# A change to a kernel

A Trainium2 kernel in raw Bass. Each change is traced through the code before it is run; then its result is given, and at the end why.

## The inputs

From the reference program:

~~~python
kernel_name = 'mk_xattn_ffn_d1_seqx_r8_f024b9'
~~~

The reference program's inputs, by name, type and shape:

~~~text
x: float32 [8, 256, 256]
ctx_512: float32 [8, 64, 64]
L0_xattn_Wq: float32 [256, 256]
L0_xattn_Wkv_expand: float32 [512, 64]
L0_xattn_Wout: float32 [256, 256]
L0_ffn_w1: float32 [1024, 256]
L0_ffn_g1: float32 [256]
L0_ffn_w2: float32 [1024, 256]
L0_ffn_g2: float32 [256]
L0_ffn_w3: float32 [256, 1024]
L0_ffn_g3: float32 [1024]
~~~

## The kernel

This version passes the check below. Parts that the changes do not touch are left out, as marked.

~~~python
import concourse.bass as bass
from concourse import mybir
from contextlib import ExitStack
fp32 = mybir.dt.float32
bf16 = mybir.dt.bfloat16
i16 = mybir.dt.int16
ALU = mybir.AluOpType
ACT = mybir.ActivationFunctionType
AX = mybir.AxisListType
P = 128
ROUND = 1.5 * 2.0 ** 23
INT_BIAS = 0x4080
MASKED = -1.0e36
CLIP = 1e-4
def need(engine, semaphore, value):
    if isinstance(value, int) and value <= 0:
        return
    engine.wait_ge(semaphore, value)
def build_program(nc, x_d, xT_d, ctxT_d, wqT_d, wkvT_d, woutT_d, w1T_d, g1_d, w2T_d, g2_d, w3T_d, g3_d, out_d):
    B, S, D = x_d.shape
    L, _, _, SK = ctxT_d.shape
    H = g3_d.shape[0]
    NH = 16
    HD = D // NH
    TB = S // P
    DC = D // P
    HC = H // P
    HPC = NH // DC
    PR = HPC // 2
    BD = TB * D
    NT = B * TB
    WN = H * D // P
    BLK = WN // P
    stack = ExitStack()
    with stack:
        def sb(name, shape, dt=fp32):
            return stack.enter_context(nc.sbuf_tensor(name, shape, dt))
        def bank(name, columns=512):
            return stack.enter_context(nc.psum_tensor(name, [P, columns], fp32))
        def sem(name):
            return stack.enter_context(nc.semaphore(name))
        x_sb = sb("x_sb", [P, NT * D])
        xT = sb("xT", [P, B, DC, S])
        w_in = sb("w_in", [P, 3 * WN])
        g12 = sb("g12", [P, 2, D])
        g3b = sb("g3b", [P, H])
        ident = sb("ident", [P, P])
# ... lines 48 to 65 left out
        neg_half = sb("neg_half", [P, NT])
# ... lines 67 to 83 left out
        w_ath = sb("w_ath", [P, 3])
        w_down = sb("w_down", [P, 1])
        wT = sb("wT", [P, 3 * WN], bf16)
        wide = bank("wide", 2048)
        bank4, bank5, bank6, bank7 = bank("bank4"), bank("bank5"), bank("bank6"), bank("bank7")
        halves = (bank6, bank7)
        down_banks, hT_banks = (bank4, bank7), (bank5, bank6)
# ... lines 91 to 104 left out
        pT_done, pT_ready, pv_done, rT_done, rT_ready, attnT_ready = map(sem, (
            "pT_done", "pT_ready", "pv_done", "rT_done", "rT_ready", "attnT_ready"))
# ... lines 107 to 109 left out
        ln_in, ln_out, ath_steps, ath_ready = map(sem, ("ln_in", "ln_out", "ath_steps", "ath_ready"))
        tanh_ready, tern_ready = sem("tanh_ready"), sem("tern_ready")
        AHEAD = 6
        def from_(b, first):
            return not isinstance(b, int) or b >= first
        def late(b):
            return isinstance(b, int) and AHEAD <= b < B
# ... lines 117 to 126 left out
        rms_eps = sb("rms_eps", [P, 1])
# ... lines 128 to 133 left out
        dq_x = sb("dq_x", [P, B * TB * 2])
        root_x = sb("root_x", [P, B * TB * 2])
        round_c = sb("round_c", [P, 2])
# ... lines 137 to 141 left out
        sum_sq = sb("sum_sq", [P, 2])
        c_h = sb("c_h", [P, 2, H])
        c_max = sb("c_max", [P, 2])
        r_h = sb("r_h", [P, 2])
        ms_h = sb("ms_h", [P, 2])
        bound_x = sb("bound_x", [P, B * TB * 2])
        bound_h = sb("bound_h", [P, 2])
        m_h = sb("m_h", [P, 2])
        rm_h = sb("rm_h", [P, 2])
        qs_h = sb("qs_h", [P, 2])
        dq_h = sb("dq_h", [P, 2])
        q_h = sb("q_h", [P, 2, H])
        hT = sb("hT", [P, 2, HC, P], bf16)
        y = sb("y", [P, 2, D])
        b_bn, b_stats, xc_ready, u_ready, b_ve, b_a, u_max_ready = map(sem, (
            "b_bn", "b_stats", "xc_ready", "u_ready", "b_ve", "b_a", "u_max_ready"))
        fbb_ready, mx_ready, rmx_ready, qsx_ready, dqx_ready, rootx_ready, boundx_ready = map(sem, (
            "fbb_ready", "mx_ready", "rmx_ready", "qsx_ready", "dqx_ready", "rootx_ready", "boundx_ready"))
        qx_ready, xT_done, xqT_ready = map(sem, ("qx_ready", "xT_done", "xqT_ready"))
        up1_done, up2_done, gate_ready, hh_ready, sq_ready, c_ready, cm_ready = map(sem, (
            "up1_done", "up2_done", "gate_ready", "hh_ready", "sq_ready", "c_ready", "cm_ready"))
        bound_ready, w_down_ready, ms_ready, r_ready, mh_ready, rmh_ready, qsh_ready, dqh_ready = map(sem, (
            "bound_ready", "w_down_ready", "ms_ready", "r_ready", "mh_ready", "rmh_ready", "qsh_ready", "dqh_ready"))
        qh_ready, hT_done, hT_ready, down_done, y_ready = map(sem, (
            "qh_ready", "hT_done", "hT_ready", "down_done", "y_ready"))
        stored = (sem("stored_even"), sem("stored_odd"))
        last_c_ready = sem("last_c_ready")
        def low_half(ap):
            return ap.bitcast(bf16).rearrange("p (n two) -> p n two", two=2)[:, :, 0]
        def schedule(engine, slot):
            for T in range(1, 3 * TB):
                slot(T, T % TB, T // TB)
            with engine.Fori(3, B - 2) as j:
                for t in range(TB):
                    slot(TB * j + t, t, j)
            for T in range(NT - 2 * TB, NT + 3):
                slot(T, T % TB, T // TB)
        def live_tile(T):
            return not isinstance(T, int) or 0 <= T < NT
        def last_tile(T):
            return isinstance(T, int) and T == NT - 1
        def tile_cols(b, t, n=D):
            return bass.ds(b * BD + t * D, n)
        with nc.Block() as block:
            @block.sync
            def _(sp):
                def load_x(b0, n):
                    return sp.dma_start(
                        x_sb[:, b0 * BD:(b0 + n) * BD].rearrange("p (n d) -> p n d", d=D),
                        x_d[b0:b0 + n].rearrange("b (t p) d -> p (b t) d", p=P))
                def load_xT(b0, n):
                    return sp.dma_start(xT[:, b0:b0 + n, :, :], xT_d[:, b0:b0 + n, :, :])
                load_xT(0, 1).then_inc(xT0_in, 16)
                sp.dma_start(ctxT[:], ctxT_d).then_inc(ctx_ld, 16)
                load_x(0, 1).then_inc(x0_in, 16)
                def load_w(i, w):
                    sp.dma_start(w_in[:, i * WN:(i + 1) * WN], w).then_inc(w_ld[i], 16)
                load_x(1, 2).then_inc(x12_in, 16)
                load_xT(1, 2).then_inc(xT12_in, 16)
                load_x(3, B - 3).then_inc(x_in, 16)
                for i, w in enumerate((w1T_d, w2T_d, w3T_d)):
                    load_w(i, w)
                sp.dma_start(woutT[:], woutT_d).then_inc(wout_ld, 16)
                load_xT(3, B - 3).then_inc(xT_in, 16)
                sp.dma_start(g12[:, 0, :], g1_d.partition_broadcast(P)).then_inc(g_ld, 16)
                sp.dma_start(g12[:, 1, :], g2_d.partition_broadcast(P)).then_inc(g_ld, 16)
                sp.dma_start(g3b[:], g3_d.partition_broadcast(P)).then_inc(g_ld, 16)
                def store(T, t):
                    need(sp, y_ready, T + 1)
                    sp.dma_start(out_d.rearrange("b s d -> (b s) d")[bass.ds(T * P, P), :],
                                 y[:, t, :]).then_inc(stored[t], 16)
                with sp.Fori(0, B) as j:
                    for t in range(TB):
                        store(TB * j + t, t)
                for t in range(TB):
                    sp.wait_ge(stored[t], 16 * B)
            @block.gpsimd
            def _(pool):
# ... lines 220 to 230 left out
                g.memset(round_c[:, 0:1], ROUND + INT_BIAS)
                g.memset(round_c[:, 1:2], -float(INT_BIAS))
                g.memset(ones[:], 1.0).then_inc(const_set, 1)
                pool.wait_ge(ones_set, 4)
                g.affine_select(out=ident[:], in_=ident[:], compare_op=ALU.is_equal, fill=0.0, base=0,
                                pattern=[[-1, P]], channel_multiplier=1).then_inc(ident_set, 1)
                g.affine_select(out=mask_h[:], in_=mask_h[:], compare_op=ALU.is_ge, fill=MASKED, base=0,
# ... lines 238 to 293 left out
                def log_branch():
# ... lines 295 to 299 left out
                    step(g.tensor_tensor(out=diff, in0=log, in1=diff, op=ALU.add))
                    g.tensor_scalar(w_ath[:], diff, 0.5 / 127, None, ALU.mult).then_inc(ath_ready, 1)
                    pool.wait_ge(ath_ready, 1)
                    g.tensor_scalar(w_down[:], w_ath[:, 2:3], CLIP / 127, None, ALU.mult).then_inc(w_down_ready, 1)
                def half_sums(b):
                    need(pool, sums_ready, b)
                    for t in range(TB):
                        need(pool, probs_ready, 2 * b + t + 1)
                        e = probs[:, t, :].rearrange("p (n h k) -> p n h k", h=2, k=SK // 2)
                        last = g.tensor_tensor(out=half_sum[:, t, :, :], in0=e[:, :, 0, :], in1=e[:, :, 1, :],
                                               op=ALU.add)
                    last.then_inc(half_ready, 1)
# ... lines 312 to 322 left out
                def token_scale(b):
                    need(pool, rmx_ready, b + 1)
                    need(pool, fbb_ready, b + 1)
                    need(pool, qx_ready, 2 * b)
                    for t in range(TB):
                        last = g.tensor_scalar(qs_x[:, t, :], rm_x[:, t, :], 127.0, fb_bound[:, t:t + 1], ALU.mult, ALU.min)
                    last.then_inc(qsx_ready, 1)
                def scaled(b):
                    need(pool, xc_ready, b + 1)
                    need(pool, qx_ready, 2 * b)
                    for t in range(TB):
                        last = g.tensor_tensor(out=u[:, t, :, :],
                                               in0=xc[:, t, :].unsqueeze(1).to_broadcast([P, 2, D]),
                                               in1=g12[:], op=ALU.mult)
                    last.then_inc(u_ready, 1)
                def iteration(j):
                    if from_(j, 3):
                        token_scale(j - 3)
                    if from_(j, 1):
                        values(j)
                    if from_(j, 2):
                        factor(j - 2)
                    if live(j + 2):
                        keys(j + 2)
                    if from_(j, 2):
                        scaled(j - 2)
                    if live(j + 1):
                        half_sums(j + 1)
                def gained(T, t):
                    need(pool, hh_ready, T + 1)
                    g.tensor_tensor(out=c_h[:, t, :], in0=hh[:, t, :], in1=g3b[:], op=ALU.mult).then_inc(c_ready, 1)
                def scales(T, t, b):
                    now, before = slice(t, t + 1), slice(1 - t, 2 - t)
                    if live_tile(T - 1):
                        need(pool, cm_ready, T)
                        need(pool, bound_ready, T)
                    if live_tile(T):
                        need(pool, sq_ready, T + 1)
                        g.tensor_tensor(out=ms_h[:, now], in0=sum_sq[:, now], in1=rms_eps[:],
                                        op=ALU.add).then_inc(ms_ready, 1)
                    if live_tile(T - 1):
                        g.tensor_scalar(m_h[:, before], c_max[:, before], bound_h[:, before], 127.0, ALU.mult,
                                        ALU.max).then_inc(mh_ready, 1)
                    if live_tile(T):
                        need(pool, ms_ready, T + 1)
                        g.tensor_tensor(out=r_h[:, now], in0=ms_h[:, now], in1=neg_half[:, 0:1],
                                        op=ALU.pow).then_inc(r_ready, 1)
                    if live_tile(T - 1):
                        need(pool, mh_ready, T)
                        need(pool, y_ready, T - 2)
                        g.tensor_tensor(out=dq_h[:, before], in0=m_h[:, before], in1=w_down[:],
                                        op=ALU.mult).then_inc(dqh_ready, 1)
                    if live_tile(T):
                        need(pool, r_ready, T + 1)
                        need(pool, boundx_ready, b + 1)
                        g.tensor_tensor(out=bound_h[:, now], in0=r_h[:, now], in1=bound_x[:, bass.ds(2 * T + 1, 1)],
                                        op=ALU.mult).then_inc(bound_ready, 1)
                def slot(T, t, b):
                    if live_tile(T) and not last_tile(T):
                        gained(T, t)
                    if t == 0 and late(b + AHEAD):
                        factor(b + AHEAD)
                        scaled(b + AHEAD)
                    scales(T, t, b)
                    if t == 1 and late(b + AHEAD):
                        token_scale(b + AHEAD)
                half_sums(0)
# ... lines 390 to 404 left out
                scaled(5)
                token_scale(5)
                slot(0, 0, 0)
                schedule(pool, slot)
            @block.tensor
            def _(pe):
                def transpose(out, in_, n=P):
                    return nc.tensor.matmul(out, in_, ident[0:n, 0:n], is_transpose=True, start=True, stop=True)
# ... lines 413 to 501 left out
                def transposed(bank_, q, n):
                    return nc.tensor.matmul(bank_[:].bitcast(bf16)[:, n * P:(n + 1) * P], low_half(q), ident_h[:],
                                            is_transpose=True, start=True, stop=True)
                def tokens_T(b, bank_):
                    need(pe, xqT_ready, b)
                    for t in range(TB):
                        need(pe, qx_ready, 2 * b + t + 1)
                        for w in range(2):
                            for c in range(DC):
                                last = transposed(bank_, q_x[:, t, w, c * P:(c + 1) * P], (t * 2 + w) * DC + c)
                    last.then_inc(xT_done, 1)
# ... lines 513 to 516 left out
                def iteration(j):
                    if live(j + 1):
                        scores(j + 1)
                    if j == 0:
                        pe.wait_ge(v_set, 2)
                    probs_T(j, 0)
                    if j == 0:
                        values_of(6, bank5)
                    if from_(j, 3):
                        need(pe, rT_ready, j)
                        tokens_T(j - 3, bank5)
                    if from_(j, 1):
                        project(j - 1)
                    probs_T(j, 1)
                    if j == 0:
                        pe.wait_ge(v_set, 4)
                    if j == 1:
                        weight_sum()
                        pe.wait_ge(ws_ready, 1)
                    if from_(j, 3):
                        need(pe, xqT_ready, j - 2)
                    if live(j + 2):
                        query(j + 2)
                    weigh(j)
                    recip_T(j)
# ... lines 542 to 548 left out
                def xqT_cols(T, n):
                    return xqT[:].rearrange("p t n k -> p (t n k)")[:, bass.ds((T * 2 * DC + n) * P, P)]
                def up(T, t, b, w):
                    if w == 0:
                        need(pe, xqT_ready, b + 1)
                        need(pe, gate_ready, T)
                    else:
                        need(pe, hh_ready, T)
                    w_cols = wT[:, w * WN:(w + 1) * WN].rearrange("p (c h) -> p c h", c=DC)
                    for n in range(H // 512):
                        for c in range(DC):
                            last = nc.tensor.matmul(wide[:, (w * 2 + n) * 512:(w * 2 + n + 1) * 512],
                                                    xqT_cols(T, w * DC + c), w_cols[:, c, n * 512:(n + 1) * 512],
                                                    start=(c == 0), stop=(c == DC - 1))
                    last.then_inc((up1_done, up2_done)[w], 1)
                def hidden_T(T, t):
                    need(pe, qh_ready, T + 1)
                    need(pe, hT_ready, T - 1)
                    for n in range(HC):
                        last = transposed(hT_banks[t], q_h[:, t, n * P:(n + 1) * P], n)
                    last.then_inc(hT_done, 1)
                def down(T, t):
                    need(pe, hT_ready, T + 1)
                    if isinstance(T, int) and T in (1, 3):
                        pe.wait_ge(xqT_ready, AHEAD + 1 + T // 2)
                    need(pe, y_ready, T - 1)
                    w_cols = wT[:, 2 * WN:3 * WN].rearrange("p (n d) -> p n d", d=D)
                    for n in range(HC):
                        last = nc.tensor.matmul(down_banks[t][:, 0:D], hT[:, t, n, :], w_cols[:, n, :],
                                                start=(n == 0), stop=(n == HC - 1))
                    last.then_inc(down_done, 1)
                def slot(T, t, b):
                    if live_tile(T + 1):
                        up(T + 1, 1 - t, b + t, 1)
                    if live_tile(T + 2):
                        up(T + 2, t, b + 1, 0)
                    if live_tile(T - 2):
                        down(T - 2, t)
                    if live_tile(T - 1):
                        hidden_T(T - 1, 1 - t)
                    if t == 0 and late(b + AHEAD - 1) and b > 0:
                        need(pe, y_ready, 2 * (b - 1))
                        tokens_T(b + AHEAD - 1, bank7)
                need(pe, shifted, 2 * B)
                up(0, 0, 0, 0)
                up(0, 0, 0, 1)
# ... lines 595 to 601 left out
                slot(0, 0, 0)
                project(7)
                tokens_T(5, bank7)
                need(pe, bank4_free, B)
                schedule(pe, slot)
            @block.scalar
            def _(act):
                a = nc.scalar
# ... lines 610 to 618 left out
                def recip_widen(b):
                    need(act, recip_ready, b + 1)
                    a.copy(recip_w[:].rearrange("p t (n d) -> p (t n) d", d=HD),
                           recip[:].rearrange("p t n -> p (t n)").unsqueeze(2).to_broadcast(
                               [P, TB * NH, HD])).then_inc(recip_wide, 1)
                def recip_T_copy(b):
                    need(act, rT_done, b + 1)
                    a.copy(recipT[:].rearrange("p c s -> p (c s)"), bank5[:]).then_inc(rT_ready, 1)
# ... lines 627 to 655 left out
                def quantise(b):
                    need(act, u_ready, b + 1)
                    need(act, qsx_ready, b + 1)
                    need(act, xT_done, b)
                    for t in range(TB):
                        for w in range(2):
                            last = a.activation(q_x[:, t, w, :], u[:, t, w, :], ACT.Identity,
                                                scale=qs_x[:, t, w:w + 1], bias=round_c[:, 0:1])
                        last.then_inc(qx_ready, 1)
                def tokens_T_copy(b, bank_):
                    need(act, xT_done, b + 1)
                    n = TB * 2 * DC * P
                    a.activation(xqT[:].rearrange("p t n k -> p (t n k)")[:, bass.ds(b * n, n)], bank_[:].bitcast(i16),
                                 ACT.Identity, bias=round_c[:, 1:2]).then_inc(xqT_ready, 1)
                def iteration(j):
                    if from_(j, 2):
                        recip_T_copy(j - 1)
                    if from_(j, 3):
                        quantise(j - 3)
                    recip_widen(j)
                    probs_T_copy(j, 0)
                    if from_(j, 3):
                        tokens_T_copy(j - 3, bank5)
                    if live(j + 1):
                        exponentials(j + 1, 0)
                    probs_T_copy(j, 1)
                    if live(j + 1):
                        exponentials(j + 1, 1)
                    if live(j + 2):
                        query_copy(j + 2)
# ... lines 686 to 714 left out
                def square(T, t, b):
                    need(act, hh_ready, T + 1)
                    need(act, rootx_ready, b + 1)
                    a.activation(sq_junk[:, t, :], hh[:, t, :], ACT.Square, scale=root_x[:, bass.ds(2 * T + 1, 1)],
                                 accum_out=sum_sq[:, t:t + 1]).then_inc(sq_ready, 1)
                def hidden_T_copy(T, t):
                    need(act, hT_done, T + 1)
                    a.activation(hT[:, t, :, :].rearrange("p n k -> p (n k)"), hT_banks[t][:].bitcast(i16), ACT.Identity,
                                 bias=round_c[:, 1:2]).then_inc(hT_ready, 1)
                def slot(T, t, b):
                    if live_tile(T + 1):
                        silu(T + 1, 1 - t, b + t)
                    if live_tile(T):
                        square(T, t, b)
                    if t == 0 and late(b + AHEAD - 1) and b > 0:
                        quantise(b + AHEAD - 1)
                    if t == 1 and late(b + AHEAD - 1) and b > 0:
                        tokens_T_copy(b + AHEAD - 1, bank7)
                    if live_tile(T - 2):
                        hidden_T_copy(T - 2, t)
                recip_T_copy(5)
                quantise(3)
                recip_widen(6)
# ... lines 738 to 751 left out
                square(0, 0, 0)
                quantise(5)
                tokens_T_copy(5, bank7)
                schedule(act, slot)
            @block.vector
            def _(dve):
                v = nc.vector
# ... lines 759 to 791 left out
                def residual(b):
                    need(dve, wo_done, b + 1)
                    cols = bass.ds(b * BD, BD)
                    v.tensor_tensor(x_sb[:, cols], bank4[:], x_sb[:, cols], ALU.add).then_inc(bank4_free, 1)
                def ternary(i):
                    need(dve, tanh_ready, i + 1)
                    v.tensor_scalar(wT[:, i * WN:(i + 1) * WN], w_in[:, i * WN:(i + 1) * WN], ROUND, ROUND, ALU.add,
                                    ALU.subtract).then_inc(tern_ready, 1)
                dve.wait_ge(ident_set, 1)
                v.tensor_copy(ident_h[:], ident[:]).then_inc(cast_set, 1)
                dve.wait_ge(const_set, 3)
                v.tensor_reduce(out=half_of[:], in_=head_of[:].rearrange("p (r h) -> p h r", h=2), op=ALU.add,
                                axis=AX.X).then_inc(half_of_set, 1)
                dve.wait_ge(wq_summed, 1)
# ... lines 806 to 820 left out
                def measure_sum(b):
                    for t in range(TB):
                        v.bn_stats(fb_bn[:, t, :], x_sb[:, tile_cols(b, t)]).then_inc(b_bn, 1)
                    need(dve, b_bn, 2 * b + 2)
                def aggregate_sum(b):
                    for t in range(TB):
                        last = v.bn_aggr(fb_mv[:, t, :], fb_bn[:, t, :])
                    last.then_inc(b_stats, 1)
# ... lines 829 to 834 left out
                def token_max(b):
                    need(dve, u_ready, b + 1)
                    v.tensor_reduce(out=u_max[:, bass.ds(b * 2 * TB, 2 * TB)].rearrange("p (t w) -> p t w", w=2), in_=u[:],
                                    op=ALU.max, axis=AX.X, apply_absolute_value=True).then_inc(u_max_ready, 1)
# ... lines 839 to 843 left out
                def dequant(b, n):
                    dve.wait_ge(u_max_ready, b + n)
                    dve.wait_ge(b_a, b + n)
                    tiles, cols = slice(b * TB, (b + n) * TB), slice(b * 2 * TB, (b + n) * 2 * TB)
                    v.tensor_tensor(m_x[:, tiles, :], u_max[:, cols].rearrange("p (t w) -> p t w", w=2),
                                    fb_a[:, tiles].unsqueeze(2).to_broadcast([P, n * TB, 2]), ALU.mult).then_inc(mx_ready, n)
                    dve.wait_ge(mx_ready, b + n)
                    v.scalar_tensor_tensor(out=dq_x[:, cols].rearrange("p (t w) -> p t w", w=2), in0=m_x[:, tiles, :],
                                           scalar=CLIP, in1=w_ath[:, 0:2].unsqueeze(1).to_broadcast([P, n * TB, 2]),
                                           op0=ALU.max, op1=ALU.mult).then_inc(dqx_ready, n)
                    dve.wait_ge(dqx_ready, b + n)
                    v.tensor_scalar(root_x[:, cols], dq_x[:, cols], float(H) ** -0.5, None,
                                    ALU.mult).then_inc(rootx_ready, n)
                    v.tensor_scalar(bound_x[:, cols], dq_x[:, cols], 127 / CLIP, None,
                                    ALU.mult).then_inc(boundx_ready, n)
                def iteration(j):
                    front = from_(j, 2)
                    sums(j)
                    if from_(j, 1):
                        divide(j - 1)
                    maximum(j + 1, 0)
                    maximum(j + 1, 1)
                    shift(j + 1, 0)
                    if from_(j, 1):
                        residual(j - 1)
                        need(dve, bank4_free, j)
                    shift(j + 1, 1)
                    if isinstance(j, int) and j == B - 2:
                        divide(j)
                    if from_(j, 1):
                        measure_sum(j - 1)
                    if front:
                        token_max(j - 2)
                    elif from_(j, 1):
                        need(dve, b_bn, 2)
                    if from_(j, 1):
                        aggregate_sum(j - 1)
                        centre(j - 1)
                    if front:
                        token_recip(j - 2)
# ... lines 884 to 909 left out
                iteration(4)
                ternary(2)
                iteration(5)
                dve.wait_ge(ath_ready, 1)
                dequant(0, 4)
                iteration(6)
                def gated(T, t):
                    need(dve, gate_ready, T + 1)
                    need(dve, up2_done, T + 1)
                    v.tensor_tensor(hh[:, t, :], gate[:, t, :], wide[:, H:2 * H], ALU.mult).then_inc(hh_ready, 1)
                def gained(T, t):
                    need(dve, hh_ready, T + 1)
                    v.tensor_tensor(c_h[:, t, :], hh[:, t, :], g3b[:], ALU.mult).then_inc(last_c_ready, 1)
                def quantise_hidden(T, t):
                    need(dve, qsh_ready, T + 1)
                    need(dve, hT_done, T - 1)
                    v.tensor_scalar(q_h[:, t, :], c_h[:, t, :], qs_h[:, t:t + 1], ROUND + INT_BIAS, ALU.mult,
                                    ALU.add).then_inc(qh_ready, 1)
                def hidden_max(T, t):
                    if last_tile(T):
                        dve.wait_ge(last_c_ready, 1)
                    else:
                        need(dve, c_ready, T + 1)
                    v.tensor_reduce(out=c_max[:, t:t + 1], in_=c_h[:, t, :], op=ALU.max, axis=AX.X,
                                    apply_absolute_value=True).then_inc(cm_ready, 1)
                def hidden_recip(T, t):
                    need(dve, cm_ready, T + 1)
                    v.reciprocal(rm_h[:, t:t + 1], c_max[:, t:t + 1]).then_inc(rmh_ready, 1)
                def hidden_scale(T, t):
                    one = slice(t, t + 1)
                    need(dve, rmh_ready, T + 1)
                    need(dve, bound_ready, T + 1)
                    v.tensor_scalar(qs_h[:, one], rm_h[:, one], 127.0, bound_h[:, one], ALU.mult, ALU.min).then_inc(qsh_ready, 1)
                def finish(T, t, b):
                    need(dve, down_done, T + 1)
                    need(dve, dqh_ready, T + 1)
                    need(dve, stored[t], 16 * b)
                    v.scalar_tensor_tensor(out=y[:, t, :], in0=down_banks[t][:, 0:D], scalar=dq_h[:, t:t + 1],
                                           in1=x_sb[:, bass.ds(T * D, D)], op0=ALU.mult,
                                           op1=ALU.add).then_inc(y_ready, 1)
                def slot(T, t, b):
                    front, measured = t == 1 and late(b + AHEAD), t == 0 and late(b + AHEAD) and T > 0
                    a = b + AHEAD
                    if live_tile(T) and not (isinstance(T, int) and T == 0):
                        gated(T, t)
                    if last_tile(T):
                        gained(T, t)
                    if live_tile(T - 1):
                        hidden_max(T - 1, 1 - t)
                    if front:
                        token_max(a)
                        token_recip(a)
                    if measured:
                        measure_sum(a)
                    if live_tile(T - 3):
                        finish(T - 3, 1 - t, b - 2 + t)
                    if measured:
                        aggregate_sum(a)
                    if measured:
                        centre(a)
                    if live_tile(T - 1):
                        hidden_recip(T - 1, 1 - t)
                    if live_tile(T - 1):
                        hidden_scale(T - 1, 1 - t)
                        quantise_hidden(T - 1, 1 - t)
                    if front:
                        dequant(a, 1)
                sums(7)
# ... lines 978 to 988 left out
                slot(0, 0, 0)
                residual(7)
                need(dve, bank4_free, 8)
                schedule(dve, slot)
def _layouts(x, ctx, wq, wkv, wout, w1, g1, w2, g2, w3, g3):
    import numpy as np
    def chunks(w):
        return w.T.reshape(w.shape[1] // P, P, w.shape[0]).transpose(1, 0, 2)
    def by_pair(w):
        return w.reshape(*w.shape[:-1], 4, 2, 32).swapaxes(-2, -3).reshape(w.shape)
    D = x.shape[2]
# ... lines 1000 to 1011 left out
_INS = ["x", "ctx_512", "L0_xattn_Wq", "L0_xattn_Wkv_expand", "L0_xattn_Wout", "L0_ffn_w1", "L0_ffn_g1",
        "L0_ffn_w2", "L0_ffn_g2", "L0_ffn_w3", "L0_ffn_g3"]
def kernel(**inputs):
# ... lines 1015 to 1019 left out
    for name, a in _layouts(*(np.asarray(inputs[name]) for name in _INS)).items():
        a = np.ascontiguousarray(a)
        arrays[f"in_{name}"] = a
        args.append(nc.dram_tensor(f"in_{name}", a.shape, mybir.dt.from_np(a.dtype), kind="ExternalInput").ap())
    out = nc.dram_tensor("out", inputs["x"].shape, fp32, kind="ExternalOutput").ap()
# ... lines 1025 to 1028 left out
~~~

## The check

Each version is built for the chip and then run in the instruction-level simulator with its race detector on. The run must end, and the outputs must be finite and agree with the reference within bounds. A version can fail by a data race, a semaphore race, a deadlock, NaN or inf, wrong values, a read of memory that it has not written, or a refusal by the build. The simulator fills memory that was never written with NaN and refuses most reads of bytes that still belong to an earlier tile. The race detector takes semaphore waits and drains, with what follows from them, as order. Queue order serves between TensorE's matmuls and transposes, except in the row-tile case below; on another engine it does not order a compute instruction's write after an earlier compute instruction's read, whatever the distance. It also counts as data races, when nothing orders them, two engines on one PSUM bank and 32-partition quadrant, reads included; two matmuls from different row tiles of one tiling mode into one bank and quadrant; and two Pool instructions in which different Q7 cores both read or both write the same 16 partitions, the cores being counted from each operand's start partition. A wait on an engine's compute instruction covers its earlier compute instructions. Most reads of SBUF or PSUM bytes last written under another tensor's name are refused, padding included.

## Change 1, to the kernel above

~~~diff
--- before.py
+++ after.py
@@ -3,6 +3,7 @@
 from contextlib import ExitStack
 fp32 = mybir.dt.float32
 bf16 = mybir.dt.bfloat16
+fp16 = mybir.dt.float16
 i16 = mybir.dt.int16
 ALU = mybir.AluOpType
 ACT = mybir.ActivationFunctionType
@@ -10,6 +11,7 @@
 P = 128
 ROUND = 1.5 * 2.0 ** 23
 INT_BIAS = 0x4080
+HALF_ROUND = 1536.0
 MASKED = -1.0e36
 CLIP = 1e-4
 def need(engine, semaphore, value):
@@ -144,14 +146,20 @@
         c_max = sb("c_max", [P, 2])
         r_h = sb("r_h", [P, 2])
         ms_h = sb("ms_h", [P, 2])
-        bound_x = sb("bound_x", [P, B * TB * 2])
-        bound_h = sb("bound_h", [P, 2])
-        m_h = sb("m_h", [P, 2])
+        bound_x = sb("bound_x", [P, NT, 2])
+        bound_h = sb("bound_h", [P, 2, 2])
+        w_least = sb("w_least", [P, 1])
         rm_h = sb("rm_h", [P, 2])
         qs_h = sb("qs_h", [P, 2])
-        dq_h = sb("dq_h", [P, 2])
-        q_h = sb("q_h", [P, 2, H])
-        hT = sb("hT", [P, 2, HC, P], bf16)
+        dq_h = sb("dq_h", [P, 4])
+        q_h = sb("q_h", [P, 2, H], fp16)
+        hT = sb("hT", [P, 2, HC, P], fp16)
+        w3 = sb("w3", [P, WN], fp16)
+        w3_sum = sb("w3_sum", [1, D], fp16)
+        ones_h = sb("ones_h", [P, 1], fp16)
+        minus_h = sb("minus_h", [1, P], fp16)
+        ident_q = sb("ident_q", [P, P], fp16)
+        half_c = sb("half_c", [P, 1])
         y = sb("y", [P, 2, D])
         b_bn, b_stats, xc_ready, u_ready, b_ve, b_a, u_max_ready = map(sem, (
             "b_bn", "b_stats", "xc_ready", "u_ready", "b_ve", "b_a", "u_max_ready"))
@@ -160,26 +168,27 @@
         qx_ready, xT_done, xqT_ready = map(sem, ("qx_ready", "xT_done", "xqT_ready"))
         up1_done, up2_done, gate_ready, hh_ready, sq_ready, c_ready, cm_ready = map(sem, (
             "up1_done", "up2_done", "gate_ready", "hh_ready", "sq_ready", "c_ready", "cm_ready"))
-        bound_ready, w_down_ready, ms_ready, r_ready, mh_ready, rmh_ready, qsh_ready, dqh_ready = map(sem, (
-            "bound_ready", "w_down_ready", "ms_ready", "r_ready", "mh_ready", "rmh_ready", "qsh_ready", "dqh_ready"))
+        bound_ready, w_down_ready, ms_ready, r_ready, rmh_ready, qsh_ready, dqh_ready = map(sem, (
+            "bound_ready", "w_down_ready", "ms_ready", "r_ready", "rmh_ready", "qsh_ready", "dqh_ready"))
         qh_ready, hT_done, hT_ready, down_done, y_ready = map(sem, (
             "qh_ready", "hT_done", "hT_ready", "down_done", "y_ready"))
         stored = (sem("stored_even"), sem("stored_odd"))
         last_c_ready = sem("last_c_ready")
+        hT_in = (sem("hT_in_even"), sem("hT_in_odd"))
+        w3_summed, w3_set, lastT_done, lastT_set = map(sem, (
+            "w3_summed", "w3_set", "lastT_done", "lastT_set"))
+        consts_h, ident_q_set, lastT_set2 = sem("consts_h"), sem("ident_q_set"), sem("lastT_set2")
         def low_half(ap):
             return ap.bitcast(bf16).rearrange("p (n two) -> p n two", two=2)[:, :, 0]
-        def schedule(engine, slot):
-            for T in range(1, 3 * TB):
-                slot(T, T % TB, T // TB)
-            with engine.Fori(3, B - 2) as j:
-                for t in range(TB):
-                    slot(TB * j + t, t, j)
-            for T in range(NT - 2 * TB, NT + 3):
+        def schedule(slot):
+            for T in range(1, NT + 4):
                 slot(T, T % TB, T // TB)
         def live_tile(T):
             return not isinstance(T, int) or 0 <= T < NT
+        def dequantised(b):
+            return max(b + 1, 4)
         def last_tile(T):
-            return isinstance(T, int) and T == NT - 1
+            return T == NT - 1
         def tile_cols(b, t, n=D):
             return bass.ds(b * BD + t * D, n)
         with nc.Block() as block:
@@ -210,9 +219,15 @@
                     need(sp, y_ready, T + 1)
                     sp.dma_start(out_d.rearrange("b s d -> (b s) d")[bass.ds(T * P, P), :],
                                  y[:, t, :]).then_inc(stored[t], 16)
-                with sp.Fori(0, B) as j:
-                    for t in range(TB):
-                        store(TB * j + t, t)
+                def transpose_hidden(T, t):
+                    need(sp, qh_ready, T + 1)
+                    need(sp, down_done, T - 1)
+                    sp.dma_start_transpose(hT[:, t, :, :], q_h[:, t, :]).then_inc(hT_in[t], 16)
+                for T in range(NT + 3):
+                    if T < NT - 1:
+                        transpose_hidden(T, T % TB)
+                    if T >= 3:
+                        store(T - 3, (T - 3) % TB)
                 for t in range(TB):
                     sp.wait_ge(stored[t], 16 * B)
             @block.gpsimd
@@ -231,6 +246,9 @@
                 g.memset(round_c[:, 0:1], ROUND + INT_BIAS)
                 g.memset(round_c[:, 1:2], -float(INT_BIAS))
                 g.memset(ones[:], 1.0).then_inc(const_set, 1)
+                g.memset(half_c[:], HALF_ROUND)
+                g.memset(ones_h[:], 1.0)
+                g.memset(minus_h[:], -HALF_ROUND).then_inc(consts_h, 1)
                 pool.wait_ge(ones_set, 4)
                 g.affine_select(out=ident[:], in_=ident[:], compare_op=ALU.is_equal, fill=0.0, base=0,
                                 pattern=[[-1, P]], channel_multiplier=1).then_inc(ident_set, 1)
@@ -301,6 +319,7 @@
                     g.tensor_scalar(w_ath[:], diff, 0.5 / 127, None, ALU.mult).then_inc(ath_ready, 1)
                     pool.wait_ge(ath_ready, 1)
                     g.tensor_scalar(w_down[:], w_ath[:, 2:3], CLIP / 127, None, ALU.mult).then_inc(w_down_ready, 1)
+                    g.tensor_scalar(w_least[:], w_ath[:, 2:3], CLIP, None, ALU.mult).then_inc(w_down_ready, 1)
                 def half_sums(b):
                     need(pool, sums_ready, b)
                     for t in range(TB):
@@ -350,40 +369,27 @@
                         half_sums(j + 1)
                 def gained(T, t):
                     need(pool, hh_ready, T + 1)
+                    need(pool, qh_ready, T - 1)
                     g.tensor_tensor(out=c_h[:, t, :], in0=hh[:, t, :], in1=g3b[:], op=ALU.mult).then_inc(c_ready, 1)
                 def scales(T, t, b):
-                    now, before = slice(t, t + 1), slice(1 - t, 2 - t)
-                    if live_tile(T - 1):
-                        need(pool, cm_ready, T)
-                        need(pool, bound_ready, T)
-                    if live_tile(T):
-                        need(pool, sq_ready, T + 1)
-                        g.tensor_tensor(out=ms_h[:, now], in0=sum_sq[:, now], in1=rms_eps[:],
-                                        op=ALU.add).then_inc(ms_ready, 1)
-                    if live_tile(T - 1):
-                        g.tensor_scalar(m_h[:, before], c_max[:, before], bound_h[:, before], 127.0, ALU.mult,
-                                        ALU.max).then_inc(mh_ready, 1)
-                    if live_tile(T):
-                        need(pool, ms_ready, T + 1)
-                        g.tensor_tensor(out=r_h[:, now], in0=ms_h[:, now], in1=neg_half[:, 0:1],
-                                        op=ALU.pow).then_inc(r_ready, 1)
-                    if live_tile(T - 1):
-                        need(pool, mh_ready, T)
-                        need(pool, y_ready, T - 2)
-                        g.tensor_tensor(out=dq_h[:, before], in0=m_h[:, before], in1=w_down[:],
-                                        op=ALU.mult).then_inc(dqh_ready, 1)
-                    if live_tile(T):
-                        need(pool, r_ready, T + 1)
-                        need(pool, boundx_ready, b + 1)
-                        g.tensor_tensor(out=bound_h[:, now], in0=r_h[:, now], in1=bound_x[:, bass.ds(2 * T + 1, 1)],
-                                        op=ALU.mult).then_inc(bound_ready, 1)
+                    now = slice(t, t + 1)
+                    need(pool, sq_ready, T + 1)
+                    g.tensor_tensor(out=ms_h[:, now], in0=sum_sq[:, now], in1=rms_eps[:], op=ALU.add).then_inc(ms_ready, 1)
+                    need(pool, ms_ready, T + 1)
+                    g.tensor_tensor(out=r_h[:, now], in0=ms_h[:, now], in1=neg_half[:, 0:1], op=ALU.pow).then_inc(r_ready, 1)
+                    need(pool, r_ready, T + 1)
+                    need(pool, boundx_ready, 2 * dequantised(b))
+                    need(pool, dqh_ready, T - 1)
+                    g.tensor_tensor(out=bound_h[:, t, :], in0=r_h[:, now].to_broadcast([P, 2]), in1=bound_x[:, T, :],
+                                    op=ALU.mult).then_inc(bound_ready, 1)
                 def slot(T, t, b):
                     if live_tile(T) and not last_tile(T):
                         gained(T, t)
                     if t == 0 and late(b + AHEAD):
                         factor(b + AHEAD)
                         scaled(b + AHEAD)
-                    scales(T, t, b)
+                    if live_tile(T):
+                        scales(T, t, b)
                     if t == 1 and late(b + AHEAD):
                         token_scale(b + AHEAD)
                 half_sums(0)
@@ -405,7 +411,7 @@
                 scaled(5)
                 token_scale(5)
                 slot(0, 0, 0)
-                schedule(pool, slot)
+                schedule(slot)
             @block.tensor
             def _(pe):
                 def transpose(out, in_, n=P):
@@ -561,34 +567,47 @@
                                                     xqT_cols(T, w * DC + c), w_cols[:, c, n * 512:(n + 1) * 512],
                                                     start=(c == 0), stop=(c == DC - 1))
                     last.then_inc((up1_done, up2_done)[w], 1)
-                def hidden_T(T, t):
+                def sum_w3():
+                    pe.wait_ge(consts_h, 1)
+                    need(pe, rT_ready, B)
+                    for n in range(HC):
+                        last = nc.tensor.matmul(bank5[0:1, 0:D], ones_h[:], w3[:, n * D:(n + 1) * D],
+                                                start=(n == 0), stop=(n == HC - 1))
+                    last.then_inc(w3_summed, 1)
+                def last_hidden_T(T, t):
                     need(pe, qh_ready, T + 1)
-                    need(pe, hT_ready, T - 1)
+                    pe.wait_ge(ident_q_set, 1)
                     for n in range(HC):
-                        last = transposed(hT_banks[t], q_h[:, t, n * P:(n + 1) * P], n)
-                    last.then_inc(hT_done, 1)
+                        last = nc.tensor.matmul(bank5[:].bitcast(fp16)[:, n * P:(n + 1) * P], q_h[:, t, n * P:(n + 1) * P],
+                                                ident_q[:], is_transpose=True, start=True, stop=True)
+                    last.then_inc(lastT_done, 1)
                 def down(T, t):
-                    need(pe, hT_ready, T + 1)
-                    if isinstance(T, int) and T in (1, 3):
-                        pe.wait_ge(xqT_ready, AHEAD + 1 + T // 2)
+                    if last_tile(T):
+                        pe.wait_ge(lastT_set, 1)
+                        pe.wait_ge(lastT_set2, 1)
+                    else:
+                        need(pe, hT_in[t], 16 * (T // 2 + 1))
+                    if T == 0:
+                        pe.wait_ge(w3_set, 1)
+                    if T == 1:
+                        pe.wait_ge(xqT_ready, AHEAD)
                     need(pe, y_ready, T - 1)
-                    w_cols = wT[:, 2 * WN:3 * WN].rearrange("p (n d) -> p n d", d=D)
                     for n in range(HC):
-                        last = nc.tensor.matmul(down_banks[t][:, 0:D], hT[:, t, n, :], w_cols[:, n, :],
-                                                start=(n == 0), stop=(n == HC - 1))
-                    last.then_inc(down_done, 1)
+                        nc.tensor.matmul(down_banks[t][:, 0:D], hT[:, t, n, :], w3[:, n * D:(n + 1) * D],
+                                         start=(n == 0), stop=False)
+                    nc.tensor.matmul(down_banks[t][:, 0:D], minus_h[:], w3_sum[:],
+                                     start=False, stop=True).then_inc(down_done, 1)
                 def slot(T, t, b):
                     if live_tile(T + 1):
                         up(T + 1, 1 - t, b + t, 1)
                     if live_tile(T + 2):
                         up(T + 2, t, b + 1, 0)
-                    if live_tile(T - 2):
-                        down(T - 2, t)
-                    if live_tile(T - 1):
-                        hidden_T(T - 1, 1 - t)
+                    if live_tile(T - 3):
+                        down(T - 3, 1 - t)
+                    if last_tile(T - 1):
+                        last_hidden_T(T - 1, 1 - t)
                     if t == 0 and late(b + AHEAD - 1) and b > 0:
-                        need(pe, y_ready, 2 * (b - 1))
-                        tokens_T(b + AHEAD - 1, bank7)
+                        tokens_T(b + AHEAD - 1, hT_banks[b % 2])
                 need(pe, shifted, 2 * B)
                 up(0, 0, 0, 0)
                 up(0, 0, 0, 1)
@@ -602,8 +621,9 @@
                 slot(0, 0, 0)
                 project(7)
                 tokens_T(5, bank7)
+                sum_w3()
                 need(pe, bank4_free, B)
-                schedule(pe, slot)
+                schedule(slot)
             @block.scalar
             def _(act):
                 a = nc.scalar
@@ -717,21 +737,28 @@
                     need(act, rootx_ready, b + 1)
                     a.activation(sq_junk[:, t, :], hh[:, t, :], ACT.Square, scale=root_x[:, bass.ds(2 * T + 1, 1)],
                                  accum_out=sum_sq[:, t:t + 1]).then_inc(sq_ready, 1)
-                def hidden_T_copy(T, t):
-                    need(act, hT_done, T + 1)
-                    a.activation(hT[:, t, :, :].rearrange("p n k -> p (n k)"), hT_banks[t][:].bitcast(i16), ACT.Identity,
-                                 bias=round_c[:, 1:2]).then_inc(hT_ready, 1)
+                def quantise_hidden(T, t):
+                    need(act, qsh_ready, T + 1)
+                    need(act, hT_in[t], 16 * (T // 2))
+                    a.activation(q_h[:, t, :], c_h[:, t, :], ACT.Identity, scale=qs_h[:, t:t + 1],
+                                 bias=half_c[:]).then_inc(qh_ready, 1)
+                def last_T_copy(t):
+                    act.wait_ge(lastT_done, 1)
+                    a.copy(hT[:, t, 0:HC // 2, :].rearrange("p n k -> p (n k)"),
+                           bank5[:].bitcast(fp16)[:, 0:H // 2]).then_inc(lastT_set, 1)
                 def slot(T, t, b):
                     if live_tile(T + 1):
                         silu(T + 1, 1 - t, b + t)
                     if live_tile(T):
                         square(T, t, b)
+                    if live_tile(T - 1):
+                        quantise_hidden(T - 1, 1 - t)
+                    if last_tile(T - 1):
+                        last_T_copy(1 - t)
                     if t == 0 and late(b + AHEAD - 1) and b > 0:
                         quantise(b + AHEAD - 1)
                     if t == 1 and late(b + AHEAD - 1) and b > 0:
-                        tokens_T_copy(b + AHEAD - 1, bank7)
-                    if live_tile(T - 2):
-                        hidden_T_copy(T - 2, t)
+                        tokens_T_copy(b + AHEAD - 1, hT_banks[b % 2])
                 recip_T_copy(5)
                 quantise(3)
                 recip_widen(6)
@@ -752,7 +779,9 @@
                 square(0, 0, 0)
                 quantise(5)
                 tokens_T_copy(5, bank7)
-                schedule(act, slot)
+                act.wait_ge(w3_summed, 1)
+                a.copy(w3_sum[:], bank5[0:1, 0:D]).then_inc(w3_set, 1)
+                schedule(slot)
             @block.vector
             def _(dve):
                 v = nc.vector
@@ -795,10 +824,11 @@
                     v.tensor_tensor(x_sb[:, cols], bank4[:], x_sb[:, cols], ALU.add).then_inc(bank4_free, 1)
                 def ternary(i):
                     need(dve, tanh_ready, i + 1)
-                    v.tensor_scalar(wT[:, i * WN:(i + 1) * WN], w_in[:, i * WN:(i + 1) * WN], ROUND, ROUND, ALU.add,
-                                    ALU.subtract).then_inc(tern_ready, 1)
+                    v.tensor_scalar(w3[:] if i == 2 else wT[:, i * WN:(i + 1) * WN], w_in[:, i * WN:(i + 1) * WN],
+                                    ROUND, ROUND, ALU.add, ALU.subtract).then_inc(tern_ready, 1)
                 dve.wait_ge(ident_set, 1)
                 v.tensor_copy(ident_h[:], ident[:]).then_inc(cast_set, 1)
+                v.tensor_copy(ident_q[:], ident[:]).then_inc(ident_q_set, 1)
                 dve.wait_ge(const_set, 3)
                 v.tensor_reduce(out=half_of[:], in_=head_of[:].rearrange("p (r h) -> p h r", h=2), op=ALU.add,
                                 axis=AX.X).then_inc(half_of_set, 1)
@@ -854,7 +884,10 @@
                     dve.wait_ge(dqx_ready, b + n)
                     v.tensor_scalar(root_x[:, cols], dq_x[:, cols], float(H) ** -0.5, None,
                                     ALU.mult).then_inc(rootx_ready, n)
-                    v.tensor_scalar(bound_x[:, cols], dq_x[:, cols], 127 / CLIP, None,
+                    v.tensor_scalar(bound_x[:, tiles, 0], dq_x[:, cols].rearrange("p (t w) -> p t w", w=2)[:, :, 1],
+                                    127 / CLIP, None, ALU.mult).then_inc(boundx_ready, n)
+                    dve.wait_ge(boundx_ready, 2 * b + n)
+                    v.tensor_scalar(bound_x[:, tiles, 1], bound_x[:, tiles, 0], w_down[:], None,
                                     ALU.mult).then_inc(boundx_ready, n)
                 def iteration(j):
                     front = from_(j, 2)
@@ -910,7 +943,7 @@
                 iteration(4)
                 ternary(2)
                 iteration(5)
-                dve.wait_ge(ath_ready, 1)
+                dve.wait_ge(w_down_ready, 2)
                 dequant(0, 4)
                 iteration(6)
                 def gated(T, t):
@@ -920,11 +953,10 @@
                 def gained(T, t):
                     need(dve, hh_ready, T + 1)
                     v.tensor_tensor(c_h[:, t, :], hh[:, t, :], g3b[:], ALU.mult).then_inc(last_c_ready, 1)
-                def quantise_hidden(T, t):
-                    need(dve, qsh_ready, T + 1)
-                    need(dve, hT_done, T - 1)
-                    v.tensor_scalar(q_h[:, t, :], c_h[:, t, :], qs_h[:, t:t + 1], ROUND + INT_BIAS, ALU.mult,
-                                    ALU.add).then_inc(qh_ready, 1)
+                def last_T_copy(t):
+                    dve.wait_ge(lastT_done, 1)
+                    v.tensor_copy(hT[:, t, HC // 2:HC, :].rearrange("p n k -> p (n k)"),
+                                  bank5[:].bitcast(fp16)[:, H // 2:H]).then_inc(lastT_set2, 1)
                 def hidden_max(T, t):
                     if last_tile(T):
                         dve.wait_ge(last_c_ready, 1)
@@ -939,39 +971,46 @@
                     one = slice(t, t + 1)
                     need(dve, rmh_ready, T + 1)
                     need(dve, bound_ready, T + 1)
-                    v.tensor_scalar(qs_h[:, one], rm_h[:, one], 127.0, bound_h[:, one], ALU.mult, ALU.min).then_inc(qsh_ready, 1)
+                    need(dve, qh_ready, T - 1)
+                    v.tensor_scalar(qs_h[:, one], rm_h[:, one], 127.0, bound_h[:, t, 0:1], ALU.mult, ALU.min).then_inc(qsh_ready, 1)
+                def hidden_worth(T, t):
+                    one = slice(t, t + 1)
+                    need(dve, y_ready, T - 3)
+                    v.tensor_scalar(dq_h[:, T % 4:T % 4 + 1], c_max[:, one], bound_h[:, t, 1:2], w_least[:], ALU.mult,
+                                    ALU.max).then_inc(dqh_ready, 1)
                 def finish(T, t, b):
                     need(dve, down_done, T + 1)
                     need(dve, dqh_ready, T + 1)
                     need(dve, stored[t], 16 * b)
-                    v.scalar_tensor_tensor(out=y[:, t, :], in0=down_banks[t][:, 0:D], scalar=dq_h[:, t:t + 1],
+                    v.scalar_tensor_tensor(out=y[:, t, :], in0=down_banks[t][:, 0:D], scalar=dq_h[:, T % 4:T % 4 + 1],
                                            in1=x_sb[:, bass.ds(T * D, D)], op0=ALU.mult,
                                            op1=ALU.add).then_inc(y_ready, 1)
                 def slot(T, t, b):
                     front, measured = t == 1 and late(b + AHEAD), t == 0 and late(b + AHEAD) and T > 0
                     a = b + AHEAD
-                    if live_tile(T) and not (isinstance(T, int) and T == 0):
+                    if live_tile(T) and T > 0:
                         gated(T, t)
                     if last_tile(T):
                         gained(T, t)
                     if live_tile(T - 1):
                         hidden_max(T - 1, 1 - t)
+                        hidden_recip(T - 1, 1 - t)
+                    if live_tile(T - 1):
+                        hidden_scale(T - 1, 1 - t)
+                        hidden_worth(T - 1, 1 - t)
                     if front:
                         token_max(a)
                         token_recip(a)
                     if measured:
                         measure_sum(a)
-                    if live_tile(T - 3):
-                        finish(T - 3, 1 - t, b - 2 + t)
+                    if last_tile(T - 1):
+                        last_T_copy(1 - t)
+                    if live_tile(T - 4):
+                        finish(T - 4, t, b - 2)
                     if measured:
                         aggregate_sum(a)
                     if measured:
                         centre(a)
-                    if live_tile(T - 1):
-                        hidden_recip(T - 1, 1 - t)
-                    if live_tile(T - 1):
-                        hidden_scale(T - 1, 1 - t)
-                        quantise_hidden(T - 1, 1 - t)
                     if front:
                         dequant(a, 1)
                 sums(7)
@@ -989,7 +1028,7 @@
                 slot(0, 0, 0)
                 residual(7)
                 need(dve, bank4_free, 8)
-                schedule(dve, slot)
+                schedule(slot)
 def _layouts(x, ctx, wq, wkv, wout, w1, g1, w2, g2, w3, g3):
     import numpy as np
     def chunks(w):
~~~

### Trace

1. Inventory, in diff order.
 - Constants: fp16 and HALF_ROUND = 1536.
 - Buffers: `bound_x` [P,NT,2]; `bound_h` [P,2,2]; `w_least`; `dq_h` [P,4]; fp16 `q_h` and `hT`; new `w3`, `w3_sum`, `ones_h`, `minus_h`, `ident_q`, `half_c`; `m_h` removed.
 - Semaphores: `mh_ready` removed; `hT_in` pair, `w3_summed`, `w3_set`, `lastT_done`, `lastT_set`, `lastT_set2`, `consts_h`, `ident_q_set` added.
 - `schedule`: fully unrolled, T = 1..NT+3.
 - SP: DMA transposes of `q_h` into `hT`, interleaved with stores.
 - Pool: new memsets, `w_least`, shorter `scales`, a `qh_ready` wait in `gained`.
 - PE: `sum_w3` and `last_hidden_T` in bank5; `down` one slot later with a K=1 correction; `tokens_T` moved to `hT_banks[b % 2]`.
 - ACT: `quantise_hidden` moved here; `last_T_copy` (first half); `w3_sum` copy.
 - DVE: `ident_q`, `w3`, second `bound_x` column, `hidden_worth`, `last_T_copy` (second half), `finish` one slot later.

2. Shapes. `recipT[...], bank5[:]` gives DC*S = 512, so with TB = 2, D = 256. The `wide` columns give H = 1024, HC = 8, WN = 2048. `residual(7)` and `bank4_free, 8` give B = 8 and NT = 16. `q_h` shrinks by 4 KiB per partition and `w3` takes 4 KiB; the small additions are about 1 KiB. The total cannot be formed, and growth is small.

3. Are the values still right? c*qs + 1536 lies within 1536 ± 127, where fp16 spacing is 1, so the fp16 output rounds to an integer. The ternary weights are exact. A column sum of `w3` is at most 1024 in size, exact in fp16. Products sum below 2^24. The last matmul adds -1536 * `w3_sum` with `start=False` over columns whose bits the n=0 `start` set. The scale max(c_max*r*bound*w_down, w_ath*CLIP) equals the old max(..., 127)*w_down, given a positive scale. Values hold.

4. `boundx_ready` counts. `dequant(0, 4)`: +4, wait for 4, +4 makes 8. Pool for b ≤ 3 waits 2*max(b+1,4) = 8. For a single block b, the wait is 2b+1 and the end is 2b+2, which is Pool's wait. The calls for blocks 4 and 5 are in omitted lines. `w_down` is read after `dve.wait_ge(w_down_ready, 2)`, which covers both Pool writes.

5. SP against the others: is there a cycle? At SP trip 5, `transpose_hidden(5,1)` waits qh 6 and down_done 4. `down(3)` is in PE slot 6 and needs hT_in of tile 3 and y_ready 2, both earlier. Then store(2) waits y_ready 3, which is `finish(2)` in DVE slot 6. At the end `down(15)` is in PE slot 18, `finish(15)` in DVE slot 19 and store(15) in SP trip 18. No cycle shows.

6. Transpose operands: 2-byte data, 128 partitions, SBUF destination, issued from SP, which fits the DMA rules. `hT` reuse is held by `need(sp, down_done, T - 1)`, and `q_h` reuse on ACT by `hT_in[t], 16 * (T // 2)`. Tile 15: quantise waits hT_in_odd 112, seven odd transposes 1..13. `hT` tile 15 is written by ACT and DVE over slot 1, last read by `down(13)`. ACT's copy waits only `lastT_done`, raised in PE slot 16 by `last_hidden_T`, which follows `down(13)` in that slot; that covers it.

7. `bound_h[:, t, :]` rewritten at T: the wait `dqh_ready, T - 1` covers `hidden_worth(T-2)` and the earlier `hidden_scale(T-2)`. `sum_sq` is covered through bound_ready T-1, then hh_ready T+1. `dq_h` has four columns and its writer waits y_ready T-3, which covers `finish(T-4)`. Clean.

8. `c_h[:, t, :]`. Readers are `hidden_max` (DVE) and now `quantise_hidden` (ACT). Pool's `gained(T)` waits `qh_ready, T - 1`, covering quantise of T-2. But tile 15 is made by DVE: `need(dve, hh_ready, T + 1)` only. Formerly quantise of tile 13 ran on DVE, so waiting on DVE's own `gated(15)` covered it. Does anything cover the ACT read now?

9. Follow that for c_h[:, 1, :]. ACT slot 14 runs `silu(15)`, `square(14)`, `quantise_hidden(13)` in that order. DVE slot 15 runs `gated(15)` after gate_ready 16 (the `silu(15)` that precedes the quantise) and up2_done 16, then `gained(15)`. up2 of tile 15 is first in PE slot 14 and waits hh_ready 15. DVE's last direct qh wait is in `hidden_scale(13)`: qh_ready 12, tiles 0..11. `finish(10)` waits down_done 11, so transposes through tile 10, and stored_even 80, which follows SP's transpose(11), so qh 12. None reaches qh 14. The body of `silu` is left out, but anything it waits on precedes the quantise in ACT's queue. So ACT's read of tile 13 and DVE's write of tile 15 are unordered: a race.

10. The tile-15 transpose. `last_hidden_T` fills bank5 (512 fp32 columns, one 2 KiB bank) with 1024 fp16. ACT: `act.wait_ge(lastT_done, 1)`, then reads columns 0..511 as fp16. DVE: `dve.wait_ge(lastT_done, 1)`, then reads columns 512..1023. Are these separate banks? No: byte ranges 0..1023 and 1024..2047 of the same bank, all four quadrants. Does one wait for the other? `lastT_set` and `lastT_set2` are awaited only by PE's `down(15)`. Neither orders the two reads. The Trainium skill's PSUM page says ACT and DVE reads of one bank and quadrant collide even at disjoint columns. That is a second race, on printed lines alone.

11. Remaining places. `tokens_T(6)` uses bank6 (b=1) and `tokens_T(7)` uses bank5 (b=2). The latter waits xqT_ready 7, and that ACT copy follows the `w3_sum` copy, so bank5 is free of it. `down(1)` in bank7 waits xqT_ready 6, the copy of block 5. `w3` before `sum_w3` has no printed direct wait on `tern_ready`; lines around it are omitted. `ident_q` has `ident_q_set`; `half_c` is set before `consts_h`, whose wait PE makes, and ACT gets it through later chains.

12. Weighing: the `c_h` conflict of step 9 comes first, around slot 15. The bank5 conflict of step 10 follows in slot 16, and no wait orders it on any schedule. Both are the same kind, so the forecast is that the race detector reports a data race.

Verdict before the run: it fails with a data race (chance of passing: 3 in 100).

### Result

The version failed with a data race.

~~~text
RaceCondition: Single-core race (core 0)
WRITE(c_h) without proper synchronization with prior op READ(c_h) which is Activation instruction #172, but this WRITE is only synchronized with Activation instructions through #170.
Prior Instruction I-2073 : ACT Activation wait:S[hT_in_odd]>=96 out=[dt.float16@q_h_set+1024:[[2048, 128], [1, 1024]]] in=[dt.float32@c_h_set+1024:[[2048, 128], [1, 1024]], dt.float32@half_c_set:[[1, 128], [1, 1]], dt.float32@qs_h_set+1:[[2, 128], [1, 1]], 0] func=ActivationFunctionType.Identity  update:S[qh_ready]++1
Current Instruction I-2697 : DVE TensorTensor wait:S[hh_ready]>=16 out=[dt.float32@c_h_set+1024:[[2048, 128], [1, 1024]]] in=[dt.float32@hh_set+1024:[[2048, 128], [1, 1024]], dt.float32@g3b_set:[[1024, 128], [1, 1024]]] op=AluOpType.mult  update:S[last_c_ready]++1
~~~

## Trying a fix

Step 9 found it: I-2697 is DVE `gained(15)`, I-2073 is ACT `quantise_hidden(13)`, waiting for `hT_in_odd` 96. The write needs `qh_ready` 14, as Pool's `gained` has through `T - 1`. Step 10's unordered bank5 reads need a wait on `lastT_set` too.

~~~diff
--- before.py
+++ after.py
@@ -953,7 +953,9 @@
                 def gained(T, t):
                     need(dve, hh_ready, T + 1)
+                    need(dve, qh_ready, T - 1)
                     v.tensor_tensor(c_h[:, t, :], hh[:, t, :], g3b[:], ALU.mult).then_inc(last_c_ready, 1)
                 def last_T_copy(t):
                     dve.wait_ge(lastT_done, 1)
+                    dve.wait_ge(lastT_set, 1)
                     v.tensor_copy(hT[:, t, HC // 2:HC, :].rearrange("p n k -> p (n k)"),
                                   bank5[:].bitcast(fp16)[:, H // 2:H]).then_inc(lastT_set2, 1)
~~~

DVE now waits for the quantise of tile 13, whose own needs come from DVE slot 14 and transposes through tile 11, so no cycle arises. Its bank5 read follows ACT's; ACT needs only `hidden_scale(15)`, earlier in DVE slot 16, and the PE transpose. No space is added. Remaining risk lies in the omitted `dequant` calls for blocks 4 and 5, the one-row matmul in `down`, and the unseen DMA transpose layout. Chance of passing: 79 in 100.

The patched version passed the check.

The patched version passed, which confirms the `qh_ready` wait; it was not run on a chip. The `lastT_set` wait was not tested alone, since the first message stopped before slot 16. Both waits cure real conflicts. The second gives up the overlap of the two halves of the tile-15 copy. Transposing the halves into two banks, such as those of `hT_banks`, would be another way to keep the reads apart. The try named too few needs for ACT: its quantise of tile 15 also waits for `hT_in_odd` 112, the transposes through tile 13. Those need nothing from DVE past slot 14, so there is still no cycle.

## Why change 1 failed

A write must wait for every earlier read of its bytes on another engine, and a count raised by an earlier instruction of that engine does not cover a later read. The architecture page says that engines run in parallel and synchronise only through semaphores.

Before the change the quantise of tile 13 ran on DVE, ahead of `gated(15)`, so DVE's own wait for `hh_ready` covered it. On a chip, tile 13 could be quantised from tile 15's values (not run).

For step 10 the rule is the PSUM page's: two engines keep apart by bank and quadrant, and disjoint columns do not help.

The trace in hindsight. The forecast was right, and step 9 decided it; steps 8, 9 and 10 hold. Step 9 leans on the left-out body of `silu`, but the message's "only synchronized with Activation instructions through #170" settles that doubt. The fault of step 10 was not reached by the failing run. The patched version orders the two bank5 reads and passed, which does not test that wait alone. Step 11 left the order of `w3` before `sum_w3` to lines not printed; `sum_w3` is not touched by the patch, and the patched version passed.

To carry over. When a reader of a double-buffered tile moves to another engine, check every writer of that buffer, including a special last-tile writer on a third engine, for a wait on the moved read. When two engines split the evacuation of a PSUM tile, check that the halves lie in different banks or different 32-partition quadrants, or that one read waits for the other.
